# A change to a kernel

A Trainium2 kernel in raw Bass. Each change is traced through the code before it is run; then its result is given, and at the end why.

## The inputs

The reference program's inputs, by name, type and shape:

~~~text
x: float32 [128, 64, 128]
ctx_1024: float32 [128, 64, 128]
mask_BxSxS2_bf0: bool [128, 64, 64]
L0_attn_Wq: float32 [128, 128]
L0_attn_bq: float32 [128]
L0_attn_Wk: float32 [128, 128]
L0_attn_bk: float32 [128]
L0_attn_Wv: float32 [128, 128]
L0_attn_bv: float32 [128]
L0_attn_Wo: float32 [128, 128]
L0_attn_bo: float32 [128]
L0_xattn_Wq: float32 [128, 128]
L0_xattn_Wk: float32 [128, 128]
L0_xattn_Wv: float32 [128, 128]
L0_xattn_Wo: float32 [128, 128]
L0_ffn_W1: float32 [8, 512, 128]
L0_ffn_W2: float32 [8, 128, 512]
L0_ffn_Wr: float32 [8, 128]
~~~

## The kernel

This version passes the check below. Parts that the changes do not touch are left out, as marked.

~~~python
import numpy as np
import concourse.bass as bass
from concourse import mybir
from contextlib import ExitStack
F32, F16, BF16, U8, U32, I32 = (mybir.dt.float32, mybir.dt.float16, mybir.dt.bfloat16, mybir.dt.uint8, mybir.dt.uint32, mybir.dt.int32)
ACT = mybir.ActivationFunctionType
ALU = mybir.AluOpType
AX = mybir.AxisListType
B, S, D = 128, 64, 128
TOK = B * S
P = 128
NT = TOK // P
GT = 4
GTOK = GT * P
G = NT // GT
GB = GTOK // S
HB = GB // 2
E, DFF, FC = 8, 512, 4
# ... lines 19 to 21 left out
IWS = 1.0 / WS
BIG = float(2.0 ** 100)
PAIRS = [(a, b) for a in range(E) for b in range(a + 1, E)]
# ... lines 25 to 37 stand in the diff
        self.dk = D // heads
        self.quads = heads // 4
        self.nh = self.quads * 2
# ... lines 41 to 47 left out
SELF = Layer("self", 8, False, (0, 1, 2, 3))
CROSS = Layer("cross", 16, True, (4, 5, 6, 7))
def wait(eng, sem, value):
    if isinstance(value, int) and value <= 0:
        return
    eng.wait_ge(sem, value)
def wait_apart(eng, sem, value, reached, count):
    value = value if isinstance(value, int) else eng.to_reg(value)
    eng.wait_ge(reached, count)
    wait(eng, sem, value)
# ... lines 58 to 61 left out
def program(nc, x, ctx_in, mask, wstack, biases, w12, wr, const, out):
    ctx = ExitStack()
    with ctx:
        def sb(name, shape, dt):
            return ctx.enter_context(nc.sbuf_tensor(name, shape, dt))
        def sem(name):
            return ctx.enter_context(nc.semaphore(name))
        X = sb("X", [P, NT, D], F32)
        ident = sb("ident", [P, P], F32)
        cst = sb("cst", [P, NX], F32)
        Wf = sb("Wf", [P, 8, D], F32)
# ... lines 73 to 77 left out
        bfull = sb("bfull", [P, 4 * D], F32)
# ... lines 79 to 83 left out
        ones2 = sb("ones2", [P, GTOK], F16)
# ... lines 85 to 103 left out
        for la in (SELF, CROSS):
            vz[la.name] = [sb(f"vz_{la.name}{i}", [P, 2, GT * la.quads, 2, 2, la.dk + 1], F32) for i in range(2)]
        pr2 = sb("pr2", [P, 1024], F32)
# ... lines 107 to 113 stand in the diff
        xs2 = sb("xs2", [P, 2 * GT, D], F32)
        xs = [xs2[:, i * GT:(i + 1) * GT, :] for i in range(2)]
        z = sb("z", [P, GT, D], F32)
# ... lines 117 to 125 left out
        token = rows_out[:, :, D + 2:RW]
        tri = sb("tri", [P, P], F16)
        ident16 = sb("ident16", [P, P], F16)
# ... lines 129 to 141 stand in the diff
        pos = sb("pos", [P, NT], U32)
        place = sb("place", [P, NJ + 1], BF16)
        lot = sb("lot", [P, 2], BF16)
# ... lines 145 to 162 left out
        sh = [qkh, xth2]
        sl = [qkl, xtl2]
        xt = [q[:].rearrange("p (c r) -> p c r", c=2) for q in cth + ctl]
# ... lines 166 to 179 stand in the diff
            sem(n) for n in "pool_ready prep wh_done w_scaled w_high w_low w_split".split())
        var_eps = sem("var_eps")
        ld_c = [sem("ld_c0"), sem("ld_c1")]
        ld_m = [sem("ld_m0"), sem("ld_m1")]
# ... lines 184 to 191 stand in the diff
        ld_t = [sem(f"ld_t{n}") for n in range(4)]
        ld_r = [sem(f"ld_r{n}") for n in range(2)]
        ld_i = [sem(f"ld_i{n}") for n in range(2)]
        put = [[sem(f"put{i}{n}") for n in range(4)] for i in range(2)]
# ... lines 196 to 211 left out
                body(g, g % 2, min(2, G - 1 - g), g // 2)
        def tiles_of(h):
            return bass.ds(h * GT, GT)
# ... lines 215 to 221 stand in the diff
            return vz[la.name][i][S * jp:S * jp + S, b2_, :, jp, :, 0:la.dk]
        @block.sync
        def _(sp):
            sp.dma_start(ident[:], const[:, 0:P]).then_inc(ld_w, 16)
            sp.dma_start(cst[:], const[:, P:P + NX]).then_inc(ld_w, 16)
            sp.dma_start(Wf[:], wstack.rearrange("w p d -> p w d")).then_inc(ld_w, 16)
            sp.dma_start(Wrf[:], wr).then_inc(ld_w, 16)
            sp.dma_start(bfull[0:1, :], biases).then_inc(ld_w, 16)
            sp.dma_start(bfull[1:2, :], biases).then_inc(ld_w, 16)
            for g in range(2):
                sp.dma_start(X[:, g * GT:(g + 1) * GT, :], x_v[g]).then_inc(ld_x[g], 16)
            with sp.Fori(1, G // 2) as j:
                for i in range(2):
                    wait_apart(sp, ld_x[i], 16 * j, ld_x[i], 16)
                    sp.dma_start(X[:, bass.ds((2 * j + i) * GT, GT), :], x_v[bass.ds(2 * j + i, 1)].rearrange("o p t d -> p (o t) d")).then_inc(ld_x[i], 16)
# ... lines 237 to 239 left out
            sp.dma_start(xd.rearrange("(p r) c -> p r c", p=P), blank[:].unsqueeze(1).to_broadcast([P, NTILE, RW])).then_inc(cleared, 16)
# ... lines 241 to 248 left out
            sc = sems["cross"]
# ... lines 250 to 291 left out
        def _(pool):
# ... lines 293 to 314 left out
            def convert(g, i):
                wait_apart(pool, ld_m[i], 16 * (g - i) + 32, pool_ready, POOL_READY)
                if not isinstance(g, int) or g >= 2:
                    wait_apart(pool, sems["cross"]["s"], (g - 1) * CROSS.nh, pool_ready, POOL_READY)
                nc.gpsimd.tensor_copy(mbf[i][:], mraw[i][:]).then_inc(mask_done, 1)
            def split(g, i):
                high, low = (whl.rearrange("p (c h d) -> p c h d", h=2, d=P)[:, :, n, :] for n in range(2))
                src = piece[i].rearrange("p (c d) -> p c d", d=P)
                wait_apart(pool, ld_piece[i], 8 * (g - i) + 16, pool_ready, POOL_READY)
                nc.gpsimd.tensor_scalar(src, src, WS, None, ALU.mult).then_inc(w_scaled, 1)
                wait_apart(pool, w_scaled, g + 1, pool_ready, POOL_READY)
                nc.gpsimd.tensor_copy(high, src).then_inc(w_high, 1)
                wait_apart(pool, w_high, g + 1, pool_ready, POOL_READY)
                nc.gpsimd.tensor_tensor(low, src, high, ALU.subtract).then_inc(w_low, 1)
                wait_apart(pool, w_low, g + 1, pool_ready, POOL_READY)
                nc.gpsimd.tensor_copy(W12[:, bass.ds(g * 2 * PIECE, 2 * PIECE)], whl).then_inc(w_split, 1)
            def low_rows(h):
                wait_apart(pool, r_hr, h + 1, pool_ready, POOL_READY)
                nc.gpsimd.tensor_tensor(xhl[:, tiles_of(h), D:2 * D], X[:, tiles_of(h), :], xhl[:, tiles_of(h), 0:D], ALU.subtract).then_inc(r_lr, 1)
            def running(p):
                wait_apart(pool, r_m, p + 1, pool_ready, POOL_READY)
                for t in range(PT):
                    tile = M16[:, tiles_of_pair(p), :][:, t, :]
                    if t:
                        wait_apart(pool, r_s, PT * p + t, pool_ready, POOL_READY)
                        nc.gpsimd.tensor_tensor(S16[:, t, :], S16[:, t - 1, :], tile, ALU.add).then_inc(r_s, 1)
                    elif first_group(p):
                        nc.gpsimd.tensor_copy(S16[:, 0, :], tile).then_inc(r_s, 1)
                    else:
                        wait_apart(pool, r_rank, p, pool_ready, POOL_READY)
                        nc.gpsimd.tensor_tensor(S16[:, 0, :], S16[:, PT - 1, :], tile, ALU.add).then_inc(r_s, 1)
            def send(tiles):
                for t in tiles:
                    if t % SEG == 0 and t >= 2 * SEG:
                        pool.wait_ge(sent[t // SEG - 2], 16 * SEG)
                    nc.gpsimd.indirect_dma_start(out=xd, out_offset=bass.IndirectOffsetOnAxis(ap=pos[:, t:t + 1], axis=0),
                                                 in_=rows_out[:, t, :], in_offset=None).then_inc(sent[t // SEG], 16)
            def attention(la, before, next_opening):
                s = sems[la.name]
                def ahead(g, i):
# ... lines 355 to 371 stand in the diff
                        ahead(g + 2, i)
                    if late:
                        send(SENT_BEFORE[g])
                    if not la.cross and follow == 0:
# ... lines 376 to 383 stand in the diff
                    if late:
                        send(SENT_AFTER[g])
                    if route and i == 1:
                        running(p - 1)
                    if not la.cross:
# ... lines 389 to 394 stand in the diff
            next_opening, next_groups = attention(CROSS, G, None)
            opening, groups = attention(SELF, 0, next_opening)
            opening()
            groups()
# ... lines 399 to 409 stand in the diff
            def give(j, i, more):
                inv_std(j, f_mv, 2 * G, f_rs)
                wait_apart(pool, f_rs, j + 1, pool_ready, POOL_READY)
                nc.gpsimd.tensor_tensor(nmr[:], mneg[:], rstd[:], ALU.mult).then_inc(f_nm, 1)
# ... lines 414 to 434 left out
        def _(pe):
# ... lines 436 to 440 left out
            def attention(la):
                s = sems[la.name]
                us = units(la)
                W = 4 * (la.dk + 1)
                def XT(g, i):
# ... lines 446 to 452 left out
                def CT(g, i):
# ... lines 454 to 474 left out
                def Vp(g, i):
                    pe.wait_ge(s["ql"], g + 1)
                    src = (cth[i], ctl[i]) if la.cross else (xth[i], xtl[i])
# ... lines 478 to 483 left out
                def scores(g, u, i):
                    n = g * la.nh + u
                    quad, half = us[u]
# ... lines 487 to 504 left out
                def less_max(g, u):
                    pe.wait_ge(s["mx"], g * la.nh + u + 1)
                    nc.tensor.matmul(SC[u % 2][:].rearrange("p (r k) -> p r k", k=S), negI[:],
                                     mx[u % 2][:].unsqueeze(2).to_broadcast([P, 8, S]),
                                     start=False, stop=True, skip_group_check=True).then_inc(s["inj"], 1)
                def flip(g, u, i):
                    n = g * la.nh + u
                    pe.wait_ge(s["ex"], n + 1)
                    wait(pe, s["ph"], n - 1)
                    for b in range(HB):
                        m = nc.tensor.transpose(TB[u % 2][:, b * P:(b + 1) * P], pr[u % 2][:, b * P:(b + 1) * P], ident[:])
                    m.then_inc(s["t"], 1)
                def values(g, u, i, early=None):
# ... lines 518 to 524 stand in the diff
                        pe.wait_ge(s["vh"], g + 1)
                    for b in range(HB):
# ... lines 527 to 536 stand in the diff
                    m.then_inc(s["at"], 1)
                def O(g, i):
                    pe.wait_ge(s["al"], g + 1)
                    for t in range(GT):
                        c = slice(t * P, (t + 1) * P)
                        m = three(M1[:, c], (ath[:, c], atl[:, c]), (Wh[:, la.wo, :], Wl[:, la.wo, :]), stop=la.cross)
                        if not la.cross:
                            m = nc.tensor.matmul(M1[:, c], ones2[:, 0:P], b2[:, 3 * D:4 * D], start=False, stop=True)
                    m.then_inc(s["o"], 1)
                def RT(h, vh):
                    pe.wait_ge(s["fin"], h + 1)
                    pe.wait_ge(s["vh"], vh)
                    wait(pe, r_xl, h)
# ... lines 550 to 552 left out
                    else:
                        pe.wait_ge(r_lr, h + 1)
                        for t in range(GT):
                            for n in range(2):
                                half = xhl[:, bass.ds(h * GT + t, 1), n * D:(n + 1) * D].rearrange("p o d -> p (o d)")
                                m = nc.tensor.matmul(M0[:, t * P:(t + 1) * P], half, ident16[:], start=n == 0, stop=n == 1)
                    m.then_inc(r_xt, 1)
                def logits(h, dst):
                    pe.wait_ge(r_xl, h + 1)
                    for t in range(GT):
# ... lines 563 to 575 stand in the diff
                    route = la.cross and not (isinstance(g, int) and g < 2)
                    ranked = la.cross and i == 0 and not (isinstance(g, int) and g < 4)
# ... lines 578 to 586 stand in the diff
                            values(g - 1, la.nh - 1, 1 - i)
                        if u + 1 < la.nh:
# ... lines 589 to 631 left out
                def last_values():
                    values(G - 1, la.nh - 1, 1)
                def last_out():
# ... lines 635 to 648 stand in the diff
            opening(None, None)
            groups()
# ... lines 651 to 654 left out
            pe.wait_ge(r_lot, 1)
            nc.tensor.matmul(bank[0][0:1, 0:NJ], lot[:, 0:1], place[:, 0:NJ], start=True, stop=True).then_inc(r_word, 1)
# ... lines 657 to 697 left out
            def turn(j, half, word, last):
                base = offsets(word, 0)
                for k in range(4):
                    i, q, follow = 4 * j + k, 4 * half + k, not (last and k == 3)
                    if k == 3 and follow:
                        word = carried()
                    if follow:
                        ahead = offsets(word, (k + 1) % 4)
# ... lines 706 to 717 left out
            first = offsets(word, 0)
# ... lines 719 to 727 left out
        def _(act):
            act.wait_ge(ld_w, 96)
            nc.scalar.activation(Wh[:], Wf[:], ACT.Copy, scale=WS).then_inc(wh_done, 1)
            def attention(la):
# ... lines 732 to 744 left out
                def classes(g, i, part):
                    act.wait_ge(s["qh"], g + 1)
                    act.wait_ge(s["kh"], g + 1)
                    for c in part:
                        src, dst, c = (qh, qzh[i], c) if c < 4 else (kh, kz[la.name][0][i], c - 4)
# ... lines 750 to 760 left out
                def ex(g, u):
                    act.wait_ge(s["inj"], g * la.nh + u + 1)
                    nc.scalar.activation(pr[u % 2][:], SC[u % 2][:], ACT.Exp).then_inc(s["ex"], 1)
                def ph(g, u):
                    act.wait_ge(s["t"], g * la.nh + u + 1)
                    nc.scalar.activation(pt[u % 2][:], TB[u % 2][:], ACT.Copy).then_inc(s["ph"], 1)
                def ah(g):
                    act.wait_ge(s["at"], g + 1)
                    nc.scalar.activation(ath[:], M1[:], ACT.Copy).then_inc(s["ah"], 1)
                def high_rows(h):
                    act.wait_ge(s["fin"], h + 1)
                    nc.scalar.activation(xhl[:, tiles_of(h), 0:D], X[:, tiles_of(h), :], ACT.Copy).then_inc(r_hr, 1)
                def rh(h):
                    act.wait_ge(r_xt, h + 1)
# ... lines 775 to 786 stand in the diff
                            ex(g, u + 1)
                        elif follow:
# ... lines 789 to 826 left out
                def last_out():
                    ah(G - 1)
                def closing():
# ... lines 830 to 838 stand in the diff
            opening(None)
            groups()
# ... lines 841 to 844 left out
            def out_fin(j, half, pair):
                if pair == 0:
                    act.wait_ge(f_nm, j + 1)
                for k in (2 * pair, 2 * pair + 1):
                    if not (isinstance(j, int) and j < 2):
                        act.wait_ge(put[half][k], 8 * (j - half))
# ... lines 851 to 873 left out
        def _(dve):
            links = [0]
            def link(ins):
                links[0] += 1
                ins.then_inc(prep, 1)
                dve.wait_ge(prep, links[0])
# ... lines 880 to 895 left out
            def attention(la):
                s = sems[la.name]
                us = units(la)
                W = 4 * (la.dk + 1)
                def low(dst, psum, high, scale, done):
                    nc.vector.scalar_tensor_tensor(out=dst, in0=psum, scalar=scale, in1=high, op0=ALU.mult, op1=ALU.subtract).then_inc(done, 1)
                def xl(g, i):
                    dve.wait_ge(s["xh"], g + 1)
                    nc.vector.tensor_tensor(xtl[i][:], M0[:], xth[i][:], ALU.subtract).then_inc(s["xl"], 1)
                def cl(g, i):
                    dve.wait_ge(s["ch"], g + 1)
                    nc.vector.tensor_tensor(ctl[i][:], M1[:], cth[i][:], ALU.subtract).then_inc(s["cl"], 1)
# ... lines 908 to 912 left out
                def classes(g, i, part):
                    dve.wait_ge(s["ql"], g + 1)
                    dve.wait_ge(s["klo"], g + 1)
                    for c in part:
                        src, dst, c = (ql, qzl[i], c) if c < 4 else (kl, kz[la.name][1][i], c - 4)
# ... lines 918 to 922 left out
                def top(g, u):
                    n = g * la.nh + u
# ... lines 925 to 943 stand in the diff
                    dve.wait_ge(s["ah"], g + 1)
                    nc.vector.tensor_tensor(atl[:], M1[:], ath[:], ALU.subtract).then_inc(s["al"], 1)
                def xg(g):
                    return X[:, bass.ds(g * GT, GT), :]
                def stats(g):
                    dve.wait_ge(s["o"], g + 1)
                    nc.vector.scalar_tensor_tensor(out=z[:], in0=M1[:].rearrange("p (t d) -> p t d", t=GT), scalar=IWS, in1=xg(g),
                                                   op0=ALU.mult, op1=ALU.add).then_inc(s["zz"], 1)
# ... lines 952 to 955 left out
                def rl(h):
                    dve.wait_ge(r_xh, h + 1)
                    nc.vector.tensor_tensor(rtl, M0[:], rth, ALU.subtract).then_inc(r_xl, 1)
                def body(g, i, follow, p):
# ... lines 960 to 981 stand in the diff
                            top(g + 1, u + 2 - la.nh)
                        if follow:
                            if u == slot(la, "QK"):
                                qkl(g + 1, 1 - i)
                        if u == slot(la, "AT") and not first:
# ... lines 987 to 999 stand in the diff
                        if follow >= 2:
                            if u == slot(la, "XT"):
                                xl(g + 2, i)
                            if la.cross and u == slot(la, "CT"):
# ... lines 1004 to 1010 stand in the diff
                def opening(last):
                    of_q, *of_k = la.class_slots.values()
# ... lines 1013 to 1029 left out
                    top(0, 1)
                    if la.cross:
                        last["finish"]()
# ... lines 1033 to 1057 stand in the diff
                for t in range(GT):
                    m = nc.vector.bn_stats(st[:, t, :], z[:, t, :])
                m.then_inc(st_sem, 1)
# ... lines 1061 to 1064 left out
            def layer_norm(rs_sem, g, dst, done):
                dve.wait_ge(rs_sem, g + 1)
                for t in range(GT):
                    m = nc.vector.tensor_scalar(dst[:, t, :], z[:, t, :], mv[:, t, 0:1], rstd[:, t:t + 1], ALU.subtract, ALU.mult)
# ... lines 1069 to 1079 stand in the diff
                steps_done = [0]
                def then(ins, last=False):
                    steps_done[0] += 1
                    if last:
                        ins.then_inc(r_m, 1)
                    else:
                        ins.then_inc(r_pick, 1)
                        dve.wait_ge(r_pick, PICKS * p + steps_done[0])
                dve.wait_ge(r_keep, 2 * p + 2)
# ... lines 1089 to 1106 left out
            def running_on(p):
                dve.wait_ge(r_m, p + 1)
                dve.wait_ge(r_rank, p)
                for t in range(PT):
                    if t:
                        dve.wait_ge(r_s, PT * p + t)
                    nc.vector.tensor_tensor(S16[:, t, :], S16[:, (t - 1) % PT, :], M16[:, PT * p + t, :], ALU.add).then_inc(r_s, 1)
            def keep(h, i, p, src):
                dve.wait_ge(r_lg, h + 1)
                wait(dve, r_m, p)
                nc.vector.tensor_copy(LG[:, i * GT:(i + 1) * GT, :], by_expert(src)).then_inc(r_keep, 1)
            def of_class(p, src):
# ... lines 1119 to 1125 stand in the diff
                nc.vector.tensor_reduce(ranks[:, tiles_of_pair(p)], product, AX.X, ALU.add).then_inc(r_r, 1)
            def gates_of(c):
                dve.wait_ge(r_ex, c + 1)
                ts = chunk(c)
                o, q, g0, g1, d = (v[:, ts] for v in (odds, share, gate0, gate1, shift))
                link(nc.vector.tensor_scalar(q, o, 1.0, None, ALU.add))
                link(nc.vector.reciprocal(q, q))
                link(nc.vector.tensor_scalar(g0, q, IWS, None, ALU.mult))
                link(nc.vector.tensor_tensor(g1, g0, o, ALU.mult))
                link(nc.vector.tensor_tensor(d, g1, g0, ALU.subtract))
                link(nc.vector.tensor_tensor(d, d, turned[:, ts], ALU.mult))
                link(nc.vector.tensor_tensor(gates[:, ts, 0], g0, d, ALU.add))
                link(nc.vector.tensor_tensor(gates[:, ts, 1], g1, d, ALU.subtract))
            def capacity(c):
# ... lines 1140 to 1156 stand in the diff
                f = found[:, 0:n, :]
                if c == 0:
                    link(nc.vector.tensor_tensor(f, M16[:, ts, :], wide(start), ALU.mult))
                else:
                    link(nc.vector.tensor_tensor(f, ranks[:, ts].unsqueeze(2).to_broadcast([P, n, NP]), wide(room), ALU.is_ge))
                    link(nc.vector.tensor_tensor(f, f, wide(more), ALU.mult))
                    link(nc.vector.tensor_tensor(f, f, wide(start), ALU.add))
                    link(nc.vector.tensor_tensor(f, f, M16[:, ts, :], ALU.mult))
# ... lines 1165 to 1173 stand in the diff
            nc.vector.memset(ones_c, 1.0).then_inc(r_r, 1)
            opening, groups, last = attention(SELF)
            opening(None)
# ... lines 1177 to 1181 left out
            def low(i, q):
                dve.wait_ge(f_s, i + 1)
                nc.vector.tensor_tensor(sl[q % 2][:], s32[q % 2], sh[q % 2][:], ALU.subtract).then_inc(f_sl, 1)
            def mix(i, q, e):
# ... lines 1186 to 1189 left out
                z4, add = zr[q // 4][:, q % 4, :], (zr if e else xa)[q // 4][:, q % 4, :]
                nc.vector.scalar_tensor_tensor(out=z4, in0=bank[4 + q % 4][:, e * P:(e + 1) * P], scalar=row_gate[q // 4][:, q % 4, e:e + 1],
                                               in1=add, op0=ALU.mult, op1=ALU.add).then_inc(f_z if e else f_a, 1)
# ... lines 1193 to 1229 left out
            mix(NTILE - 1, 3, 1)
            spread(NTILE - 1, 3)
            moments(NJ - 1)
# ... lines 1233 to 1242 stand in the diff
           L0_attn_bo, L0_xattn_Wq, L0_xattn_Wk, L0_xattn_Wv, L0_xattn_Wo, L0_ffn_W1, L0_ffn_W2, L0_ffn_Wr):
    import concourse.bacc as bacc
# ... lines 1245 to 1252 left out
    const = np.zeros((P, P + NX), np.float32)
    const[:, 0:P] = np.eye(P)
    for la in (SELF, CROSS):
        head = np.arange(P) // la.dk
        quad, pair, second = head // 4, head % 4 // 2, head % 2
# ... lines 1258 to 1260 left out
    const[:, P + 16:P + 24] = np.arange(E) - E
    const[:, P + 24:2 * P + 24] = np.triu(np.ones((P, P)), 1) - 1
    o = 2 * P + 24
# ... lines 1264 to 1272 stand in the diff
        "x": np.asarray(x), "ctx_in": np.asarray(ctx_1024), "mask": np.asarray(mask_BxSxS2_bf0),
        "wstack": wstack, "biases": biases,
# ... lines 1275 to 1280 left out
    for name, a in arrays.items():
        feeds[f"{name}_dram"] = np.ascontiguousarray(a)
        args.append(nc.dram_tensor(f"{name}_dram", a.shape, mybir.dt.from_np(a.dtype), kind="ExternalInput").ap())
    args.append(nc.dram_tensor("out_dram", (B, S, D), F32, kind="ExternalOutput").ap())
    program(nc, *args)
    return run_bass_kernel_spmd(nc, [feeds], core_ids=[0]).results[0]["out_dram"]
~~~

## The check

Each version is built for the chip and then run in the instruction-level simulator with its race detector on. The run must end, and the outputs must be finite and agree with the reference within bounds. A version can fail by a data race, a semaphore race, a deadlock, NaN or inf, wrong values, a read of memory that it has not written, or a refusal by the build. The simulator fills memory that was never written with NaN and refuses most reads of bytes that still belong to an earlier tile.

## Change 1, to the kernel above

~~~diff
--- before.py
+++ after.py
@@ -25,13 +25,13 @@
 NP = len(PAIRS)
 NTILE = 4 * ((TOK // P + NP - 1 + 3) // 4)
 NJ = NTILE // 4
-GA = 10
+CHUNKS = (0, 10, 14, 16)
 PT = 2 * GT
 NPAIR = G // 2
 ROW = 2 * D + 8
 RW = ROW // 2
 SEG = 16
-NX = 24 + P + 3 * NP + 2 + NJ
+NX = 24 + P + 4 * NP + 2 + NJ
 class Layer:
     def __init__(self, name, heads, cross, w):
         self.name, self.cross = name, cross
@@ -107,7 +107,7 @@
         pr = [pr2[:, i * 512:(i + 1) * 512] for i in range(2)]
         pt = [sb(f"pt{i}", [P, 512], F32) for i in range(2)]
         mx = [sb(f"mx{i}", [P, 8], BF16) for i in range(2)]
-        rc = [sb(f"rc{i}", [P, HB, 4], F32) for i in range(2)]
+        rc = [sb(f"rc{i}", [P, GB, 4], F32) for i in range(2)]
         at = [sb(f"at{i}", [P, GT, D], F32) for i in range(2)]
         ath = sb("ath", [P, GTOK], F16)
         atl = sb("atl", [P, GTOK], F16)
@@ -129,13 +129,13 @@
         vz_flat = [v[:].rearrange("p a n b c e -> p (a n b c e)") for v in vz["self"]]
         M16 = vz_flat[0].bitcast(F16)[:, 0:NP * NT].rearrange("p (t c) -> p t c", c=NP)
         rth, rtl = (vz_flat[1].bitcast(F16)[:, n * GTOK:(n + 1) * GTOK] for n in range(2))
-        found = vz_flat[1][:, GTOK:GTOK + 2 * GA * NP].rearrange("p (t c) -> p t c", c=NP)
+        found = vz_flat[1][:, GTOK:GTOK + 20 * NP].rearrange("p (t c) -> p t c", c=NP)
         S16 = blow[:].bitcast(F16)[:, 0:PT * NP].rearrange("p (t c) -> p t c", c=NP)
         product = blow[:, PT * NP // 2:PT * NP // 2 + PT * NP].rearrange("p (t c) -> p t c", c=NP)
         left, same = (bfull[:, n * PT * E:(n + 1) * PT * E].rearrange("p (t e) -> p t e", e=E) for n in range(2))
-        best, first, next_best, second, lesser, both, key = (bfull[:, 380 + PT * n:380 + PT * (n + 1)] for n in range(7))
-        LG = bfull[:, 440:440 + PT * E].rearrange("p (t e) -> p t e", e=E)
-        tab = bfull[:, 2 * PT * E:2 * PT * E + 9 * NP].rearrange("p (n c) -> p n c", c=NP)
+        best, first, next_best, second, lesser, both, key = (bfull[:, 440 + PT * n:440 + PT * (n + 1)] for n in range(7))
+        LG = Wf[:].rearrange("p w d -> p (w d)")[:, 10 * NT:10 * NT + PT * E].rearrange("p (t e) -> p t e", e=E)
+        tab = bfull[:, 2 * PT * E:2 * PT * E + 11 * NP].rearrange("p (n c) -> p n c", c=NP)
         gap, turned, ranks, odds, share, gate0, gate1, shift, base = (
             Wf[:].rearrange("p w d -> p (w d)")[:, n * NT:(n + 1) * NT] for n in range(9))
         blocks = Wf[:].rearrange("p w d -> p (w d)")[:, 9 * NT:9 * NT + NP].bitcast(I32)
@@ -166,14 +166,14 @@
         psum = ctx.enter_context(nc.psum_tensor("psum", [P, 8 * 512], F32))
         bank = [psum[:, i * 512:(i + 1) * 512] for i in range(8)]
         SC, TB, PVB, M0, M1 = bank[0:2], bank[2:4], bank[4:6], bank[6], bank[7]
-        lead = PVB[1][:, 144:]
+        lead = [PVB[1][:, 288:], PVB[0][:, 288:]]
         last_lg, last_rk = SC, TB
         def by_expert(v):
             return v[:, 0:GT * E].rearrange("p (t e) -> p t e", e=E)
         def by_class(v):
             return v[:, 0:PT * NP].rearrange("p (t c) -> p t c", c=NP)
         def totals(v):
-            return v[:, PT * NP:PT * NP + NP]
+            return v[:, 0:NP]
         ld_x = [sem("ld_x0"), sem("ld_x1")]
         ld_w, ld_piece = sem("ld_w"), [sem("ld_piece0"), sem("ld_piece1")]
         pool_ready, prep, wh_done, w_scaled, w_high, w_low, w_split = (
@@ -184,8 +184,8 @@
         mask_done = sem("mask_done")
         NAMES = ("xs xt xh xl ct ch cl q qh ql k kh klo kl kz v vh s mx inj ex t ph pv rc nm at ah al o zz st mv rs fin").split()
         sems = {la.name: {n: sem(f"{la.name}_{n}") for n in NAMES} for la in (SELF, CROSS)}
-        r_xt, r_xh, r_xl, r_lg, r_hr, r_lr, r_pick, r_m, r_s, r_rank, r_r, r_prod, r_keep, r_ex, r_pos, r_lot, r_word, r_tab, r_id, cleared = (sem(n) for n in (
-            "r_xt r_xh r_xl r_lg r_hr r_lr r_pick r_m r_s r_rank r_r r_prod r_keep r_ex r_pos r_lot r_word r_tab r_id cleared".split()))
+        r_xt, r_xh, r_xl, r_lg, r_hr, r_lr, r_pick, r_m, r_s, r_rank, r_r, r_prod, r_keep, r_ex, r_pos, r_lot, r_word, r_tab, r_id, r_count, cleared = (sem(n) for n in (
+            "r_xt r_xh r_xl r_lg r_hr r_lr r_pick r_m r_s r_rank r_r r_prod r_keep r_ex r_pos r_lot r_word r_tab r_id r_count cleared".split()))
         sent = [sem(f"sent{n}") for n in range(NT // SEG)]
         f_h, f_si, f_s, f_sl, f_y, f_xs, f_a, f_z, f_st, f_ag, f_mv, f_rs, f_nm, f_fin = (sem(n) for n in (
             "f_h f_si f_s f_sl f_y f_xs f_a f_z f_st f_ag f_mv f_rs f_nm f_fin".split()))
@@ -215,7 +215,8 @@
         def tiles_of_pair(p):
             return bass.ds(p * PT, PT)
         def chunk(c):
-            return slice(0, GA * GT) if c == 0 else slice(GA * GT, NT)
+            return slice(CHUNKS[c] * GT, CHUNKS[c + 1] * GT)
+        first_tables = CHUNKS[1] + 2
         def vsrc(la, b2_, jp):
             return M0[S * b2_:S * b2_ + S, :].rearrange("p (n j c d) -> p n j c d", j=2, c=2, d=la.dk)[:, :, jp]
         def vdst(la, i, b2_, jp):
@@ -355,17 +356,17 @@
                     if not la.cross:
                         wait_apart(pool, ld_x[i], 8 * (g - i) + 16, pool_ready, POOL_READY)
                     stage(g, i, s["xs"], s["xt"])
-                    if la.cross:
-                        convert(g, i)
                 def opening():
                     if la.cross:
                         pool.wait_ge(sems["self"]["xt"], G)
                         pool.wait_ge(sems["self"]["fin"], 2)
-                    ahead(0, 0)
-                    ahead(1, 1)
+                    for g in range(2):
+                        ahead(g, g)
+                        if la.cross:
+                            convert(g, g)
                 def body(g, i, follow, p):
                     route = la.cross and not (isinstance(g, int) and g < 2)
-                    late = la.cross and isinstance(g, int) and g >= GA + 2
+                    late = la.cross and isinstance(g, int) and g >= first_tables
                     if route:
                         low_rows(g - 2)
                     if follow >= 2:
@@ -376,8 +377,10 @@
                         next_opening()
                     if not first_group(g):
                         inv_std(g - 1, s["mv"], before, s["rs"])
-                    if late and g == GA + 2:
-                        pool.wait_ge(r_lr, GA)
+                    if la.cross and follow >= 2:
+                        convert(g + 2, i)
+                    if late and g == first_tables:
+                        pool.wait_ge(r_lr, CHUNKS[1])
                         pool.wait_ge(r_id, 1)
                         pool.wait_ge(cleared, 16)
                         pool.wait_ge(r_pos, 2)
@@ -389,6 +392,8 @@
                         split(g, i)
                 def groups():
                     over_groups(la, pool, body)
+                    if la.cross:
+                        low_rows(G - 2)
                     inv_std(G - 1, s["mv"], before, s["rs"])
                 return opening, groups
             pool.wait_ge(pool_ready, POOL_READY)
@@ -399,11 +404,13 @@
             pool.wait_ge(sems["self"]["fin"], G)
             nc.gpsimd.iota(token, pattern=[[P, NT], [0, 2]], base=0, channel_multiplier=1).then_inc(r_id, 1)
             next_groups()
-            for h in range(G - 2, G):
-                low_rows(h)
+            pool.wait_ge(r_pos, 3)
+            send(range(chunk(1).start, chunk(1).start + 4))
+            low_rows(G - 1)
+            send(range(chunk(1).start + 4, chunk(1).stop))
             pool.wait_ge(r_lr, G)
             pool.wait_ge(r_pos, 4)
-            send(range(GA * GT, NT))
+            send(range(chunk(2).start, chunk(2).stop))
             def take(j, i):
                 wait_apart(pool, ld_r[i], 8 * (j - i) + 16, pool_ready, POOL_READY)
                 nc.gpsimd.tensor_tensor(xa[i], row16[i][:, :, 0:D], row16[i][:, :, D:2 * D], ALU.add).then_inc(f_xs, 1)
@@ -518,7 +525,13 @@
                     n = g * la.nh + u
                     quad, half = us[u]
                     pe.wait_ge(s["ph"], n + 1)
-                    wait(pe, s["nm"], n - 1)
+                    if not la.cross:
+                        wait(pe, s["nm"], n - 1)
+                        dst = PVB[u % 2]
+                    else:
+                        if u % 2 == 0:
+                            wait(pe, s["nm"], g * (la.nh // 2) + u // 2 - 1)
+                        dst = PVB[u // 2 % 2][:, u % 2 * HB * W:]
                     if early:
                         early()
                     if u == 0:
@@ -527,10 +540,10 @@
                         bb = half * HB + b
                         c = slice(b * P, (b + 1) * P)
                         v = vz[la.name][i][:, bb % 2, (bb // 2) * la.quads + quad].rearrange("p j c d -> p (j c d)")
-                        m = nc.tensor.matmul(PVB[u % 2][:, b * W:(b + 1) * W], pt[u % 2][:, c], v, start=True, stop=True)
+                        m = nc.tensor.matmul(dst[:, b * W:(b + 1) * W], pt[u % 2][:, c], v, start=True, stop=True)
                     m.then_inc(s["pv"], 1)
                 def AT(g, i):
-                    pe.wait_ge(s["nm"], (g + 1) * la.nh)
+                    pe.wait_ge(s["nm"], (g + 1) * (la.nh // 2 if la.cross else la.nh))
                     pe.wait_ge(s["klo"], min(g + 3, G) if isinstance(g, int) else g + 3)
                     for t in range(GT):
                         m = nc.tensor.transpose(M1[:, t * P:(t + 1) * P], at[i][:, t, :], ident[:])
@@ -563,13 +576,13 @@
                         rows = [q[:, t * P:(t + 1) * P] for q in (rth, rtl)]
                         m = three(by_expert(dst)[:, t, :], rows, (Wrh[:], Wrl[:]), skip_group_check=True)
                     m.then_inc(r_lg, 1)
-                def rank(p, dst, total=False):
+                def count(dst):
+                    nc.tensor.matmul(totals(dst), ones2[:, 0:P], S16[:, PT - 1, :], start=True, stop=True, skip_group_check=True).then_inc(r_count, 1)
+                def rank(p, dst):
                     pe.wait_ge(r_s, PT * (p + 1))
                     flat = dst[:, 0:PT * NP]
                     nc.tensor.matmul(flat, tri[:], M16[:, tiles_of_pair(p), :].rearrange("p t c -> p (t c)"), start=True, stop=False, skip_group_check=True)
                     m = nc.tensor.matmul(flat, ones2[:, 0:P], S16.rearrange("p t c -> p (t c)"), start=False, stop=True, skip_group_check=True)
-                    if total:
-                        m = nc.tensor.matmul(totals(dst), ones2[:, 0:P], S16[:, PT - 1, :], start=True, stop=True, skip_group_check=True)
                     m.then_inc(r_rank, 1)
                 def body(g, i, follow, p):
                     first = first_group(g)
@@ -578,9 +591,13 @@
                     for u in range(la.nh):
                         flip(g, u, i)
                         if ranked and u == slot(la, "RANK"):
-                            values(g, u - 1, i, lambda: rank(p - 2, lead, isinstance(g, int) and g == GA + 2))
+                            values(g, u - 1, i, lambda: rank(p - 2, lead[0]))
                         elif route and u == slot(la, "LG"):
-                            values(g, u - 1, i, lambda: logits(g - 2, lead))
+                            def narrow():
+                                if isinstance(g, int) and g == first_tables:
+                                    count(lead[1][:, GT * E:])
+                                logits(g - 2, lead[1])
+                            values(g, u - 1, i, narrow)
                         elif u > 0:
                             values(g, u - 1, i)
                         elif not first:
@@ -635,14 +652,19 @@
                     AT(G - 1, 1)
                     O(G - 1, 1)
                 def closing():
+                    last_values()
                     RT(G - 2, G)
-                    last_values()
+                    AT(G - 1, 1)
+                    pe.wait_ge(r_s, PT * (NPAIR - 1))
+                    count(last_rk[0][:, PT * NP:])
                     rank(NPAIR - 2, last_rk[0])
                     logits(G - 2, last_lg[0])
-                    last_out()
+                    O(G - 1, 1)
                     RT(G - 1, G)
                     logits(G - 1, last_lg[1])
-                    rank(NPAIR - 1, last_rk[1], True)
+                    pe.wait_ge(r_s, PT * NPAIR)
+                    count(last_rk[1][:, PT * NP:])
+                    rank(NPAIR - 1, last_rk[1])
                 return opening, lambda: over_groups(la, pe, body), closing if la.cross else (last_values, last_out)
             pe.wait_ge(prep, PREP)
             opening, groups, last = attention(SELF)
@@ -775,12 +797,12 @@
                     wait(act, r_lg, h)
                     nc.scalar.activation(rth, M0[:], ACT.Copy).then_inc(r_xh, 1)
                 def odds_of(c):
-                    act.wait_ge(r_m, GA // 2 if c == 0 else NPAIR)
+                    act.wait_ge(r_m, CHUNKS[c + 1] // 2)
                     nc.scalar.activation(odds[:, chunk(c)], gap[:, chunk(c)], ACT.Exp, scale=IWS).then_inc(r_ex, 1)
                 def body(g, i, follow, p):
                     route = la.cross and not (isinstance(g, int) and g < 2)
                     for u in range(la.nh):
-                        if la.cross and u == 0 and isinstance(g, int) and g == GA + 2:
+                        if la.cross and u == 0 and isinstance(g, int) and g == first_tables:
                             odds_of(0)
                         ph(g, u)
                         if u + 1 < la.nh:
@@ -830,9 +852,10 @@
                     rh(G - 2)
                     high_rows(G - 2)
                     last_out()
+                    odds_of(1)
                     rh(G - 1)
                     high_rows(G - 1)
-                    odds_of(1)
+                    odds_of(2)
                 return opening, lambda: over_groups(la, act, body), closing if la.cross else last_out
             act.wait_ge(pool_ready, POOL_READY)
             opening, groups, last_out = attention(SELF)
@@ -925,19 +948,22 @@
                     dve.wait_ge(s["s"], n + 1)
                     nc.vector.tensor_reduce(mx[u % 2][:], SC[u % 2][:].rearrange("p (r k) -> p r k", k=S), AX.X, ALU.max).then_inc(s["mx"], 1)
                 def norm(g, u, i):
-                    n = g * la.nh + u
                     quad, half = us[u]
-                    dve.wait_ge(s["pv"], n + 1)
-                    pv = PVB[u % 2][:, 0:HB * W].rearrange("p (b jc e) -> p b jc e", b=HB, jc=4)
-                    nc.vector.reciprocal(rc[u % 2][:], pv[:, :, :, la.dk]).then_inc(s["rc"], 1)
+                    many = 2 * HB if la.cross else HB
+                    dve.wait_ge(s["pv"], g * la.nh + u + 1)
+                    n = g * (la.nh // 2) + u // 2 if la.cross else g * la.nh + u
+                    k = (u // 2 if la.cross else u) % 2
+                    raw = PVB[k][:, 0:many * W]
+                    recip = rc[k][:, 0:many]
+                    nc.vector.reciprocal(recip, raw.rearrange("p (b jc e) -> p b jc e", b=many, jc=4)[:, :, :, la.dk]).then_inc(s["rc"], 1)
                     dve.wait_ge(s["rc"], n + 1)
+                    ts = slice(0, GT) if la.cross else slice(half * 2, half * 2 + 2)
                     for c in range(2):
                         for b2_ in range(2):
                             rows = slice(S * c, S * c + S)
-                            src = PVB[u % 2][rows, 0:HB * W].rearrange("p (t b j c e) -> p t b j c e", t=HB // 2, b=2, j=2, c=2)[:, :, b2_, :, c, 0:la.dk]
-                            r = rc[u % 2][rows].rearrange("p (t b) (j c) -> p t b j c", b=2, c=2)[:, :, b2_, :, c].unsqueeze(3).to_broadcast([S, HB // 2, 2, la.dk])
-                            dst = at[i][S * b2_:S * b2_ + S, half * 2:half * 2 + 2, :].rearrange(
-                                "p t (c n j e) -> p t c n j e", c=2, n=la.quads, j=2)[:, :, c, quad]
+                            src = raw[rows].rearrange("p (t b j c e) -> p t b j c e", t=many // 2, b=2, j=2, c=2)[:, :, b2_, :, c, 0:la.dk]
+                            r = recip[rows].rearrange("p (t b) (j c) -> p t b j c", b=2, c=2)[:, :, b2_, :, c].unsqueeze(3).to_broadcast([S, many // 2, 2, la.dk])
+                            dst = at[i][S * b2_:S * b2_ + S, ts, :].rearrange("p t (c n j e) -> p t c n j e", c=2, n=la.quads, j=2)[:, :, c, quad]
                             m = nc.vector.tensor_tensor(dst, src, r, ALU.mult)
                     m.then_inc(s["nm"], 1)
                 def al(g):
@@ -960,22 +986,23 @@
                     first = first_group(g)
                     route = la.cross and not (isinstance(g, int) and g < 2)
                     ranked = la.cross and i == 0 and not (isinstance(g, int) and g < 4)
-                    tables = la.cross and isinstance(g, int) and g == GA + 2
+                    tables = la.cross and isinstance(g, int) and g == first_tables
                     for u in range(la.nh):
                         if u == slot(la, "O") + 1 and not first:
                             stats(g - 1)
-                        if ranked and u == slot(la, "RANK"):
+                        if ranked and u == slot(la, "RANK") + 1:
                             dve.wait_ge(s["pv"], g * la.nh + u)
-                            of_class(p - 2, lead)
+                            of_class(p - 2, lead[0])
+                        if route and u == slot(la, "LG") + 1:
+                            dve.wait_ge(s["pv"], g * la.nh + u)
                             if tables:
-                                whole(lead)
-                        if route and u == slot(la, "LG"):
-                            dve.wait_ge(s["pv"], g * la.nh + u)
-                            keep(g - 2, i, p - 1, lead)
-                        if u > 0:
-                            norm(g, u - 1, i)
-                        elif not first:
-                            norm(g - 1, la.nh - 1, 1 - i)
+                                whole(0, lead[1][:, GT * E:])
+                            keep(g - 2, i, p - 1, lead[1])
+                        if not la.cross or u % 2 == 0:
+                            if u > 0:
+                                norm(g, u - 1, i)
+                            elif not first:
+                                norm(g - 1, la.nh - 1, 1 - i)
                         if u + 2 < la.nh:
                             top(g, u + 2)
                         elif follow:
@@ -987,13 +1014,12 @@
                             al(g - 1)
                         if tables and u == 1:
                             gates_of(0)
-                        if ranked and u == slot(la, "OWN"):
+                        if ranked and u == slot(la, "RANK") + 1:
                             own_rank(p - 2)
-                            if tables:
-                                capacity(0)
-                        if tables and u == slot(la, "OWN") + 1:
+                        if tables and u == slot(la, "LG") + 1:
+                            capacity(0)
                             place_rows(0, 0)
-                        if tables and u == slot(la, "OWN") + 2:
+                        if tables and u == slot(la, "LG") + 2:
                             place_rows(0, 1)
                         if route and u == slot(la, "RT"):
                             rl(g - 2)
@@ -1004,7 +1030,7 @@
                                 cl(g + 2, i)
                         if follow and u in la.class_slots:
                             classes(g + 1, 1 - i, la.class_slots[u])
-                        if u == slot(la, "O") + 1 and not first:
+                        if u == slot(la, "FIN") and not first:
                             finish(g - 1)
                     if route and i == 1:
                         select(p - 1)
@@ -1033,25 +1059,29 @@
                 last = {"norm": lambda: norm(G - 1, la.nh - 1, 1), "al": lambda: al(G - 1),
                         "stats": lambda: stats(G - 1), "finish": lambda: finish(G - 1)}
                 def closing():
+                    last["norm"]()
                     rl(G - 2)
-                    last["norm"]()
                     last["al"]()
+                    of_class(NPAIR - 2, last_rk[0])
+                    whole(1, last_rk[0][:, PT * NP:])
+                    own_rank(NPAIR - 2)
+                    gates_of(1)
                     last["stats"]()
-                    of_class(NPAIR - 2, last_rk[0])
-                    own_rank(NPAIR - 2)
                     keep(G - 2, 0, NPAIR - 1, last_lg[0])
+                    capacity(1)
+                    place_rows(1, 0)
                     last["finish"]()
                     rl(G - 1)
                     keep(G - 1, 1, NPAIR - 1, last_lg[1])
                     select(NPAIR - 1)
                     running_on(NPAIR - 1)
-                    gates_of(1)
+                    after_rows()
+                    gates_of(2)
                     of_class(NPAIR - 1, last_rk[1])
-                    whole(last_rk[1])
+                    whole(2, last_rk[1][:, PT * NP:])
                     own_rank(NPAIR - 1)
-                    capacity(1)
-                    place_rows(1, 0)
-                    place_rows(1, 1)
+                    capacity(2)
+                    place_rows(2, 0)
                     words()
                 return opening, lambda: over_groups(la, dve, body), closing if la.cross else last
             def layer_stats(st_sem, mv_sem, g):
@@ -1069,11 +1099,12 @@
                 m.then_inc(done, 1)
             low_index = cst[:, 16:24].unsqueeze(1).to_broadcast([P, PT, E])
             o = 24 + P
-            code, steps = cst[:, o:o + NP], cst[:, o + NP:o + 3 * NP]
-            lane_rows = cst[:, o + 3 * NP:o + 3 * NP + 1]
-            room, start, ends, more, shifted, ones_c, past, past_b = (tab[:, n] for n in (0, 1, 2, 4, 5, 6, 7, 8))
-            ends_both = tab[:, 2:4].rearrange("p n c -> p (n c)")
-            past_both = tab[:, 7:9].rearrange("p n c -> p (n c)")
+            code, steps = cst[:, o:o + NP], cst[:, o + NP:o + 4 * NP]
+            lane_rows = cst[:, o + 4 * NP:o + 4 * NP + 1]
+            room, start, more, shifted, ones_c = (tab[:, n] for n in (0, 1, 5, 6, 7))
+            ends = [tab[:, 2 + c] for c in range(3)]
+            past = tab[:, 8]
+            ends_all, past_all = (tab[:, n:n + 3].rearrange("p n c -> p (n c)") for n in (2, 8))
             def each(v):
                 return v.unsqueeze(2).to_broadcast([P, PT, E])
             def select(p):
@@ -1119,7 +1150,8 @@
                 dve.wait_ge(r_rank, p + 1)
                 dve.wait_ge(r_r, p + 1)
                 nc.vector.tensor_tensor(product, M16[:, tiles_of_pair(p), :], by_class(src), ALU.mult).then_inc(r_prod, 1)
-            def whole(src):
+            def whole(c, src):
+                dve.wait_ge(r_count, c + 1)
                 link(nc.vector.tensor_scalar(blocks, totals(src), float(P - 1), None, ALU.add))
             def own_rank(p):
                 dve.wait_ge(r_prod, p + 1)
@@ -1140,17 +1172,22 @@
                 link(nc.vector.tensor_scalar(blocks, blocks, 7, None, ALU.arith_shift_right))
                 if c == 0:
                     link(nc.vector.tensor_scalar(room, blocks, float(P), None, ALU.mult))
-                    link(nc.vector.tensor_tensor_scan(tab[:, 2], ones_c, room, 0.0, ALU.mult, ALU.add))
-                    link(nc.vector.tensor_tensor(start, tab[:, 2], room, ALU.subtract))
+                    link(nc.vector.tensor_tensor_scan(ends[0], ones_c, room, 0.0, ALU.mult, ALU.add))
+                    link(nc.vector.tensor_tensor(start, ends[0], room, ALU.subtract))
                 else:
                     link(nc.vector.tensor_scalar(shifted, blocks, float(P), None, ALU.mult))
                     link(nc.vector.tensor_tensor(more, shifted, room, ALU.subtract))
                     link(nc.vector.tensor_tensor_scan(past, ones_c, more, 0.0, ALU.mult, ALU.add))
-                    link(nc.vector.tensor_scalar(tab[:, 3], past, tab[:, 2, NP - 1:NP], None, ALU.add))
-                    link(nc.vector.tensor_tensor(more, tab[:, 3], shifted, ALU.subtract))
+                    link(nc.vector.tensor_scalar(ends[c], past, ends[c - 1][:, NP - 1:NP], None, ALU.add))
+                    link(nc.vector.tensor_tensor(more, ends[c], shifted, ALU.subtract))
                     link(nc.vector.tensor_tensor(more, more, start, ALU.subtract))
+            def after_rows():
+                link(nc.vector.tensor_tensor(past, shifted, room, ALU.is_gt))
+                link(nc.vector.tensor_tensor(past, past, more, ALU.mult))
+                link(nc.vector.tensor_tensor(start, start, past, ALU.add))
+                link(nc.vector.tensor_copy(room, shifted))
             def place_rows(c, part):
-                n = (chunk(c).stop - chunk(c).start) // 2
+                n = (chunk(c).stop - chunk(c).start) // (2 if c == 0 else 1)
                 ts = slice(chunk(c).start + part * n, chunk(c).start + (part + 1) * n)
                 def wide(v):
                     return v.unsqueeze(1).to_broadcast([P, n, NP])
@@ -1165,9 +1202,9 @@
                 link(nc.vector.tensor_reduce(base[:, ts], f, AX.X, ALU.add))
                 nc.vector.tensor_tensor(pos[:, ts], base[:, ts], ranks[:, ts], ALU.add).then_inc(r_pos, 1)
             def words():
-                link(nc.vector.tensor_scalar(past_both, ends_both, lane_rows, None, ALU.is_le))
-                link(nc.vector.tensor_tensor(past_both, past_both, steps, ALU.mult))
-                link(nc.vector.tensor_reduce(best[:, 0:1], past_both, AX.X, ALU.add))
+                link(nc.vector.tensor_scalar(past_all, ends_all, lane_rows, None, ALU.is_le))
+                link(nc.vector.tensor_tensor(past_all, past_all, steps, ALU.mult))
+                link(nc.vector.tensor_reduce(best[:, 0:1], past_all, AX.X, ALU.add))
                 nc.vector.tensor_scalar(lot[:, 0:1], best[:, 0:1], 1.0, None, ALU.add).then_inc(r_lot, 1)
                 dve.wait_ge(r_word, 1)
                 nc.vector.tensor_copy(tabw[0:1, :], bank[0][0:1, 0:NJ]).then_inc(r_tab, 1)
@@ -1233,10 +1270,10 @@
 POOL_READY = 5 + 4 * 4 + 4
 PREP = 12
 PICKS = 15
-SENT_BEFORE = {12: range(0), 13: range(4, 12), 14: range(15, 24), 15: range(28, 37)}
-SENT_AFTER = {12: range(0, 4), 13: range(12, 15), 14: range(24, 28), 15: range(37, 40)}
-SLOTS = {"self": {"QK": 0, "V": 1, "AT": 1, "O": 2, "XT": 3},
-         "cross": {"QK": 0, "V": 2, "AT": 3, "O": 4, "XT": 5, "CT": 6, "HIGH": 1, "RANK": 2, "OWN": 3, "RT": 4, "LG": 6}}
+SENT_BEFORE = {12: range(0), 13: range(4, 10), 14: range(15, 22), 15: range(28, 35)}
+SENT_AFTER = {12: range(0, 4), 13: range(10, 15), 14: range(22, 28), 15: range(35, 40)}
+SLOTS = {"self": {"QK": 0, "V": 1, "AT": 1, "O": 2, "XT": 3, "FIN": 3},
+         "cross": {"QK": 0, "V": 2, "AT": 3, "O": 4, "XT": 5, "CT": 6, "FIN": 7, "HIGH": 1, "RT": 3, "RANK": 3, "LG": 5}}
 def slot(la, what):
     return SLOTS[la.name][what]
 def kernel(x, ctx_1024, mask_BxSxS2_bf0, L0_attn_Wq, L0_attn_bq, L0_attn_Wk, L0_attn_bk, L0_attn_Wv, L0_attn_bv, L0_attn_Wo,
@@ -1264,9 +1301,9 @@
     first, second = (np.array([pair[n] for pair in PAIRS]) for n in range(2))
     rows = E * first + second
     const[:, o:o + NP] = rows - 9 * E
-    const[:, o + NP:o + 2 * NP] = np.append(np.diff(rows), rows[0] - rows[-1])
-    const[:, o + 2 * NP:o + 3 * NP] = np.append(np.diff(rows), 0)
-    const[:, o + 3 * NP] = np.arange(P) * P
+    steps = [np.append(np.diff(rows), last) for last in [rows[0] - rows[-1]] * 2 + [0]]
+    const[:, o + NP:o + 4 * NP] = np.concatenate(steps)
+    const[:, o + 4 * NP] = np.arange(P) * P
     lanes = np.arange(NTILE)
     const[lanes, P + NX - NJ + lanes // 4] = float(E) ** (2 * (lanes % 4))
     arrays = {
~~~

### Trace

1. The hunks in order.
 - Constants: `CHUNKS` replaces `GA`; `NX` grows by 28 columns.
 - `rc` doubles to `[P, GB, 4]`; `found`, the scratch offsets in `bfull` (440 up), `LG` (now in `Wf`) and `tab` (11 rows) change.
 - `lead` becomes two PSUM slices; `totals` starts at 0; semaphore `r_count` is new; `chunk` takes three chunks.
 - Pool: `convert` leaves `ahead`; `low_rows(G - 2)` and the late sends move.
 - PE: cross units share a bank by pairs; `count` splits from `rank`; `closing` is reordered.
 - ACT: `odds_of` gets three chunks.
 - DVE: paired `norm`, moved slots, new `closing`, `after_rows`, three tables.
 - Host: slots, send ranges, constant columns.

2. Sizes. NT=64, G=16, NP=28, PT=8. `tab` covers `bfull` columns 128 to 436; the seven vectors cover 440 to 496 of 512. `left` and `same` end at 128. In `Wf`, nine vectors end at 576, `blocks` at 604, and `LG` is 640 to 704 of 1024. `found` ends at 512+560=1072 of the self `vz` row, 2·8·2·2·17=1088. Nothing overlaps. SBUF growth is 64 bytes for each `rc` and 112 for `cst`.

3. PSUM widths. Cross W=36, so HB·W=144 and a pair fills 0 to 288. `lead[0]` is bank 5 columns 288 to 512, exactly the 224 that `rank` writes. `lead[1]` is bank 4: logits use 32 columns, the count the next 28. Self uses 272 columns. All stay in one bank.

4. Can PE write a PVB bank that DVE still reads? Pair n=4g+u//2 uses bank n%2. `wait(pe, s["nm"], g * (la.nh // 2) + u // 2 - 1)` asks for n-1 finished pairs, 0 to n-2, and n-2 was the last in that bank. First trip: n=0 and 1 need no wait on this layer, and the old u=0 and u=1 likewise touched banks 4 and 5 first without one; ordering against the self layer's last `norm` lies in left-out opening lines. Middle, g=4, u=2: n=17, nm≥16. Last, g=15, u=6: n=63, nm≥62. Odd u needs no wait: `norm` waits for pv of the odd unit and runs only at even u.

5. `rank(p - 2, lead[0])` runs inside `values(g, 2)`, after its nm wait. DVE reads it at u=4 after pv≥8g+4, so units 2 and 3 have landed. The next bank-5 writer is `values(g, 6)`, which needs nm≥4g+2, pair 4g+1, normed after `of_class` in the same u. The logits run inside `values(g, 4)` with nm≥4g+1; `keep` reads at u=6 before `norm(g, 5)`, and `values(g+1, 0)` needs nm≥4g+3. The Trainium skill says collisions go by bank and quadrant, so disjoint columns would not suffice; these waits separate the engines altogether.

6. Accumulation bits. Rank's start=True and start=False matmuls are adjacent on PE, as are each `three` group's; count and values are single matmuls. The skill's rule that a first matmul clears the whole bank's bits harms no open group.

7. The paired `norm`. `raw` splits as t=4, b=2, j=2, c=2, e=9: 288. `recip` is [P,8,4], viewed t=4, b=2, j=2, c=2. The destination is four tiles, j, 8: shapes match. AT waits (g+1)·4. `quad` comes from the odd unit, so this needs `units` to list halves innermost; that function is left out, and nothing printed contradicts it.

8. `count` at g=12 has no wait on `r_s`. Is S16 ready? `rank(4)` two slots earlier waited r_s≥40, tiles 0 to 39, which is chunk 0. Can `running(5)` overwrite `S16[:, 7]` first? It waits r_m≥6, from `select(5)` in body 13, after `whole(0)` waited r_count≥1. Ordered. In closing, r_s≥56 is pair 6, groups 0 to 13, chunk 1's end; `running_on(7)` comes after `whole(1)` waited r_count≥2. The last count waits r_s≥64.

9. Closing for deadlock. DVE norm gives nm=64; PE `RT(14)` needs fin≥15, given at body 15's FIN slot; AT, then ACT `ah(15)`, DVE `al`. PE rank(6) needs Pool `running(6)`, whose r_m≥7 comes from `select(6)` at the end of body 15. DVE `of_class(6)`, `whole(1)`, and `gates_of(1)` need r_ex≥2: `odds_of(1)` waits r_m≥7. PE logits(14) needs r_xl≥15 from `rl(14)`, already issued. `O(15)` needs al only. `stats(15)` leads Pool `inv_std(15)`; before it `low_rows(14)` waits r_hr=15 from ACT, which depends on `RT(14)` alone. `RT(14)` must take the branch without `r_lr`, since in the old order too `high_rows(14)` follows `rh(14)`. `finish(15)`, RT(15), select(7), odds_of(2) with r_m≥8 follow. No cycle. TB[0] and TB[1] are free after `last_values` waited `ph`.

10. Moved slots. `rl` at u=3 follows RT at PE u=3, and AT's `al` in the same u depends on PE only. Pool `convert(g + 2)` now follows `inv_std(g - 1)`; it needs all scores of group g, and scores of g+2 need it, so there is slack. At g=12 `inv_std(11)` precedes the wait r_pos≥2, while DVE u=7 places rows before `finish(11)`: compatible.

11. Does `send(range(40, 44))` read low rows that Pool has not finished? Right before it `pool.wait_ge(r_pos, 3)` stands; the old r_lr≥16 wait comes later, and Pool issue order alone, without a wait on that or a later Pool instruction, proves nothing. In the branch `pe.wait_ge(r_lr, h + 1)`, RT(13) waits r_lr≥14, and leads through `rh`, `rl(13)` and `place_rows(1, 0)` to r_pos=3. This covers tiles 40 to 55 if RT(13) takes that branch; the condition is in lines 550 to 552, left out. Step 9 forces the other branch only for the closing calls. Group 15 is sent last, after r_lr≥G.

12. Arithmetic. Chunk 1: position = ends[1]-shifted+rank when rank≥room, else start+rank. `after_rows` moves start to that base only where shifted>room, and sets room=shifted; chunk 2 ranks are at least the chunk 1 count, so the later block is right. `ends_all` is rows 2 to 4, written by capacity 0, 1, 2; `past_all` is rows 8 to 10. The steps columns wrap to rows[0] twice, then 0. `lane_rows` is at o+4·NP on both sides. r_pos reaches 2, 3, 4. `place_rows` lengths are 20, 16, 8. Send ranges cover 0 to 39 once.

13. Weighing: no certain fault appears. The riskiest new access is the early send of tiles 40 to 55, closed through `pe.wait_ge(r_lr, h + 1)` if RT(13) uses it; next is the pair order in `units`. The bank sharing closes with the nm wait. The forecast is a pass, with a data race at the early send as the main alternative.

Verdict before the run: it passes the check (chance of passing: 74 in 100).

### Result

The version passed the check. It also gave the right result on a Trainium2 chip.

## Why change 1 passed

A near version failed with a data race:

~~~text
PsumBankConflict: PSUM bank conflict (core 0): DVE READ(psum) and the earlier PE WRITE(psum) both use PSUM bank 2, partitions 0-31, and nothing orders them: the earlier instruction is PE instruction #5864 and engine DVE is only synchronized with PE instructions through #5863.
Prior Instruction I-5560 :  PE Matmult out=[dt.float32@psum_set+1248:[[4096, 128], [1, 28]]] in=[dt.float16@blow_set+196:[[1024, 128], [1, 28]], dt.float16@ones2_set:[[512, 128], [1, 128]]] start_tensor_calc=True stop_tensor_calc=True tile_size=(128, 128) tile_position=(0, 0)  update:S[r_count]++1
[cut]
~~~

From that version to this one:

~~~diff
--- before.py
+++ after.py
@@ -656,12 +656,14 @@
                     RT(G - 2, G)
                     AT(G - 1, 1)
+                    pe.wait_ge(r_s, PT * (NPAIR - 1))
+                    count(last_rk[0][:, PT * NP:])
                     rank(NPAIR - 2, last_rk[0])
-                    count(last_rk[0][:, PT * NP:])
                     logits(G - 2, last_lg[0])
                     O(G - 1, 1)
                     RT(G - 1, G)
                     logits(G - 1, last_lg[1])
+                    pe.wait_ge(r_s, PT * NPAIR)
+                    count(last_rk[1][:, PT * NP:])
                     rank(NPAIR - 1, last_rk[1])
-                    count(last_rk[1][:, PT * NP:])
                 return opening, lambda: over_groups(la, pe, body), closing if la.cross else (last_values, last_out)
             pe.wait_ge(prep, PREP)
~~~

In `closing`, `count(last_rk[0][:, PT * NP:])` and `rank(NPAIR - 2, last_rk[0])` write one PSUM bank: TB[0], bank 2. DVE's `of_class(NPAIR - 2, last_rk[0])` then reads the rank columns, waiting only on `r_rank` and `r_r`. It does not wait on `r_count`; `whole` does, but only afterwards.

In the passing version `count` stands before `rank`. The Trainium skill states that matmuls complete in program order, so `r_rank` also covers the count. The added `pe.wait_ge(r_s, PT * (NPAIR - 1))` replaces the wait that `count` would otherwise get from `rank`.

The near version put `count` last. Its message names the PE write at `psum_set+1248`, which is 2·512 + 224: bank 2, just past the rank's 224 columns. The input offset 196 = 7·28 is `S16[:, PT - 1, :]`, and the update is `r_count`. DVE was synchronized only through #5863, likely rank's last matmul. The reading instruction is cut off; it is likely the multiply in `of_class`. The columns are disjoint, but by the skill a bank and quadrant collide whatever the columns. The deciding rule comes from skill and message together. The second pair has the same order in bank 3.

The trace in hindsight. Two clauses were false, though neither changes the forecast. Step 10 says that `al` depends on PE only, but `al` waits on `s["ah"]`, which ACT raises in `ah` after PE's AT. Step 9 reads as if `of_class(6)` and `whole(1)` need r_ex≥2, but only `gates_of` waits on `r_ex`; `of_class` waits on `r_rank` and `r_r`, and `whole` on `r_count`. The pass was reached without its riskiest place. Step 5 applied the bank rule to `lead`, banks 4 and 5, and closed it properly with the `nm` and `pv` waits. For the closing counts, steps 8 and 9 treated only S16 readiness and overwriting, deadlock and the earlier ACT reads of TB. Neither asked whether `of_class` reads bank 2 while `count` writes it, and neither cited the order of `count` before `rank`.

Step 7 rested on the left-out `units`, and step 11 on the left-out condition of `RT`. The simulator run found no fault at either: the pair order gives right values, and the early send, the alternative named in step 13, raised no race. The correct chip result agrees, though a correct result alone does not prove that order.

To carry over. When a second matmul with its own semaphore writes another column range of a PSUM bank, check that every other engine's access to that bank either waits for the last matmul issued there, not just for the one whose columns it reads, or is itself waited for by PE before that matmul.
